# A change to a kernel

A Trainium2 kernel in raw Bass. Each change is traced through the code before it is run; then its result is given, and at the end why.

## The inputs

From the reference program:

~~~python
kernel_name = 'mk_flamingo_gated_d4_seqx_r8_6dfb48'
~~~

The reference program's inputs, by name, type and shape:

~~~text
x: float32 [4, 512, 128]
ctx_1024: float32 [4, 77, 128]
mask_Bx1xSxS2_if1: int32 [4, 1, 512, 77]
mask_BxS2_bk0: bool [4, 77]
g_xattn: float32 [4]
g_ffn: float32 [4]
L0_xattn_qkv_w: float32 [384, 128]
L0_xattn_qkv_b: float32 [384]
L0_xattn_sa_out_w: float32 [128, 128]
L0_xattn_sa_out_b: float32 [128]
L0_xattn_in_proj_w: float32 [384, 128]
L0_xattn_in_proj_b: float32 [384]
L0_xattn_mha_out_w: float32 [128, 128]
L0_xattn_mha_out_b: float32 [128]
L0_xattn_lin1_w: float32 [512, 128]
L0_xattn_lin1_b: float32 [512]
L0_xattn_lin2_w: float32 [128, 512]
L0_xattn_lin2_b: float32 [128]
L0_xattn_ln1_g: float32 [128]
L0_xattn_ln1_b: float32 [128]
L0_xattn_ln2_g: float32 [128]
L0_xattn_ln2_b: float32 [128]
L0_xattn_ln3_g: float32 [128]
L0_xattn_ln3_b: float32 [128]
L0_ffn_gate_w: float32 [16, 128]
L0_ffn_gate_b: float32 [16]
L0_ffn_We1: float32 [16, 128, 64]
L0_ffn_be1: float32 [16, 64]
L0_ffn_We2: float32 [16, 64, 128]
L0_ffn_be2: float32 [16, 128]
L0_ffn_We3: float32 [16, 128, 64]
L0_ffn_be3: float32 [16, 64]
L0_ffn_ws1: float32 [128, 128]
L0_ffn_bs1: float32 [128]
L0_ffn_ws2: float32 [128, 128]
L0_ffn_bs2: float32 [128]
L0_ffn_ws3: float32 [128, 128]
L0_ffn_bs3: float32 [128]
L1_xattn_Wv: float32 [8, 8]
L1_xattn_Wk: float32 [8, 8]
L1_xattn_Wq: float32 [8, 8]
L1_xattn_Wo: float32 [128, 128]
L1_xattn_bo: float32 [128]
L1_ffn_gate_w: float32 [8, 128]
L1_ffn_gate_b: float32 [8]
L1_ffn_W1: float32 [8, 128, 512]
L1_ffn_b1: float32 [8, 512]
L1_ffn_W2: float32 [8, 512, 128]
L1_ffn_b2: float32 [8, 128]
L2_xattn_ln_x_w: float32 [128]
L2_xattn_ln_x_b: float32 [128]
L2_xattn_ln_l_w: float32 [128]
L2_xattn_ln_l_b: float32 [128]
L2_xattn_Wq: float32 [128, 512]
L2_xattn_Wkv: float32 [128, 1024]
L2_xattn_q_scale: float32 [64]
L2_xattn_k_scale: float32 [64]
L2_xattn_Wo: float32 [512, 128]
L2_xattn_ln_o_w: float32 [128]
L2_xattn_ln_o_b: float32 [128]
L2_ffn_gate_w: float32 [8, 128]
L2_ffn_expert_bias: float32 [8]
L2_ffn_w1: float32 [8, 128, 352]
L2_ffn_w2: float32 [8, 352, 128]
L2_ffn_w3: float32 [8, 128, 352]
L3_xattn_Wq1: float32 [128, 128]
L3_xattn_Wk1: float32 [128, 128]
L3_xattn_Wv1: float32 [128, 128]
L3_xattn_Wq2: float32 [128, 128]
L3_xattn_Wk2: float32 [128, 128]
L3_xattn_Wv2: float32 [128, 128]
L3_xattn_fc1_w: float32 [128, 128]
L3_xattn_fc1_b: float32 [128]
L3_xattn_fc2_w: float32 [128, 128]
L3_xattn_fc2_b: float32 [128]
L3_xattn_ln1_g: float32 [128]
L3_xattn_ln1_b: float32 [128]
L3_xattn_ln2_g: float32 [128]
L3_xattn_ln2_b: float32 [128]
L3_xattn_ln3_g: float32 [128]
L3_xattn_ln3_b: float32 [128]
L3_ffn_W_fc: float32 [512, 128]
L3_ffn_b_fc: float32 [512]
L3_ffn_A_fc: float32 [16, 128]
L3_ffn_B_fc: float32 [512, 16]
L3_ffn_W_proj: float32 [128, 512]
L3_ffn_b_proj: float32 [128]
L3_ffn_A_proj: float32 [16, 512]
L3_ffn_B_proj: float32 [128, 16]
~~~

## The kernel

This version passes the check below. Parts that the changes do not touch are left out, as marked.

~~~python
from contextlib import ExitStack
import concourse.bass as bass
from concourse import mybir
F32 = mybir.dt.float32
I32 = mybir.dt.int32
U8 = mybir.dt.uint8
U16 = mybir.dt.uint16
BF16 = mybir.dt.bfloat16
ALU = mybir.AluOpType
ACT = mybir.ActivationFunctionType
AX = mybir.AxisListType
P = 128
# ... lines 13 to 49 left out
def flamingo_kernel(nc, x, ctx_t, ctx_k, attn_mask, key_mask, gates, blocks, cols, rows, consts, picks, gate16, be2, l1_gate, l2_gate, We1, We2, We3, W1, W2, w1, w2, w3,
                    A_fc, B_fc, A_proj, B_proj, out):
    with ExitStack() as ctx:
        def sb(name, shape, dt=F32):
            return ctx.enter_context(nc.sbuf_tensor(name, shape, dt))
# ... lines 55 to 73 left out
        l1w2_sb = sb("l1w2_sb", [P, 8, 4, P])
        l2w1_sb = sb("l2w1_sb", [P, 8, HID])
        l2w3_sb = sb("l2w3_sb", [P, 8, HID])
        l2w2_sb = sb("l2w2_sb", [P, 8, 3, P])
        gates_sb = sb("gates_sb", [P, 8])
        tg_sb = sb("tg_sb", [P, 8])
        gb_sb = sb("gb_sb", [P, 8])
        half_sb = sb("half_sb", [P, 16])
        carry_sb = sb("carry_sb", [P, 16])
        lora_sb = sb("lora_sb", [16, 2, 512 + P])
        def blk(name):
            return blocks_sb[:, BLOCKS.index(name), :]
        def col(name):
            i = COLS.index(name)
            return cols_sb[:, i:i + 1]
        def const(name):
            a, b = CONST_AT[name]
            return consts_sb[:, a:b]
        ident = const("ident")
        def expert_pick(e):
            return picks_sb[0:24, P + e:P + e + 1].bitcast(BF16).to_broadcast([24, P])
        def pair_pick(p):
            return picks_sb[0:48, P + 8 + p * P:P + 8 + (p + 1) * P].bitcast(BF16)
        XT = [sb(f"XT{j}", [P, T]) for j in range(J)]
        FA = [sb(f"FA{j}", [P, T]) for j in range(J)]
        FB = [sb(f"FB{j}", [P, T]) for j in range(J)]
        FC = [sb(f"FC{j}", [P, T]) for j in range(J)]
        XN = [sb(f"XN{j}", [P, NT, P]) for j in range(J)]
        ctxT = [sb(f"ctxT{j}", [P, S2]) for j in range(J)]
        stats = [sb(f"stats{j}", [P, NT, 6]) for j in range(J)]
# ... lines 104 to 109 stand in the diff
            a = arena[0:rows_, used[0]:used[0] + n]
            used[0] += n
            assert used[0] <= 15104, used[0]
            return a
        ctx_tok = [sb(f"ctx_tok{j}", [S2, P]) for j in range(J)]
        key_ok = [sb(f"key_ok{j}", [S2, 1], U8) for j in range(J)]
        loaded = sem("loaded")
        loaded_l0_moe = sem("loaded_l0_moe")
        loaded_later = sem("loaded_later")
        inputs = sem("inputs")
        outputs = sem("outputs")
        chain_d = sem("vector_chain")
        chain_a = sem("scalar_chain")
        chain_p = sem("pool_chain")
        pass_done = sem("pass_done")
        cleared = sem("cleared")
        setup_done = sem("setup_done")
        setup_pe = sem("setup_pe")
        setup_act = sem("setup_act")
        setup_pool = sem("setup_pool")
        per_pass = []
        def psem(name):
            per_pass.append(sem(name))
            return per_pass[-1]
        norm_in = psem("norm_in")
        norm_var = psem("norm_var")
        norm_eps = psem("norm_eps")
        norm_rstd = psem("norm_rstd")
        norm_xn = psem("norm_xn")
        norm_out = psem("norm_out")
        norm_T = psem("norm_T")
        norm = Order(*NORMS)
        class Chain:
            def __init__(self, eng, s):
                self.eng, self.s, self.n = eng, s, 0
            def tag(self, ins):
                ins.then_inc(self.s, 1)
                self.n += 1
            def settle(self):
                if self.n:
                    self.eng.wait_ge(self.s, self.n)
# ... lines 151 to 156 stand in the diff
            return last
        def pe_keep_warm(dst, n):
            for _ in range(n):
                nc.tensor.matmul(dst, picks_sb[:, 0:P].bitcast(BF16), picks_sb[:, 0:T].bitcast(BF16),
                                 start=True, stop=True)
        def pe_norm_in(pe, name, j, src):
            pe_turn(pe, src, bank(j, 3)).then_inc(norm_in, 1)
            if j == J - 1:
                pe_keep_warm(bank(j, 2), 12)
        def pe_norm_out(pe, name, j):
            pe.wait_ge(norm_xn, norm(name, j))
            pe_turn(pe, XN[j][:, :, :].rearrange("p t f -> p (t f)"), bank(j, 2)).then_inc(norm_out, 1)
        def dve_norm(dve, ch, name):
            for j in range(J):
                dve.wait_ge(norm_in, norm(name, j))
                for t in range(NT):
                    ch.tag(nc.vector.bn_stats(stats[j][:, t, :], bank(j, 3)[:, t * P:(t + 1) * P]))
                ch.settle()
                for t in range(NT):
                    last = nc.vector.bn_aggr(mv[j][:, t, :], stats[j][:, t, :])
                last.then_inc(norm_var, 1)
            for j in range(J):
                dve.wait_ge(norm_rstd, norm(name, j))
                for t in range(NT):
                    last = nc.vector.tensor_scalar(XN[j][:, t, :], bank(j, 3)[:, t * P:(t + 1) * P],
                                                   mv[j][:, t, 0:1], rstd[j][:, t:t + 1],
                                                   ALU.subtract, ALU.mult)
                last.then_inc(norm_xn, 1)
        def pool_norm(pool, name):
# ... lines 186 to 287 left out
        def att_act(act, layer, scale):
            units, base = att_units[layer], att_base[layer]
            def exps(n):
                u = base + n
                act.wait_ge(att_centred, u + 1)
                nc.scalar.activation(weights[u % 3], weights[u % 3], ACT.Exp, scale=scale).then_inc(att_exps, 1)
# ... lines 294 to 377 left out
            for j in range(J):
                pe.wait_ge(l0_act, l0_a("ca", j))
                nc.tensor.matmul(bank(j, 2), blk("l0_mo"), FC[j][:, :], start=True, stop=True).then_inc(l0_prod, 1)
            for j in range(J):
                pe.wait_ge(l0_dve, l0_d("r2", j))
                pe_norm_in(pe, "l0_2", j, FB[j][:, :])
            for j in range(J):
                pe_norm_out(pe, "l0_2", j)
            for j in range(J):
                pe.wait_ge(norm_T, norm("l0_2", j))
                for c in range(4):
                    last = nc.tensor.matmul(bank(j, c), blk(f"l0_up{c}"), FA[j][:, :], start=True, stop=True)
                last.then_inc(l0_prod, 1)
            for j in range(J):
                pe.wait_ge(l0_act, l0_a("up", j))
                for c in range(4):
                    last = nc.tensor.matmul(bank(j, 0), blk(f"l0_down{c}"), hidden[j][:, c * T:(c + 1) * T],
                                            start=(c == 0), stop=(c == 3))
                last.then_inc(l0_prod, 1)
            for j in range(J):
                pe.wait_ge(l0_dve, l0_d("r3", j))
                pe_norm_in(pe, "l0_3", j, FB[j][:, :])
            for j in range(J):
                pe_norm_out(pe, "l0_3", j)
        def l0_attn_act(act):
            for j in range(J):
                act.wait_ge(l0_prod, l0_p("kv", j))
                nc.scalar.activation(k_feat[j], bank(j, 0)[:, 0:S2], ACT.Identity, bias=col("l0_bk"))\
                    .then_inc(l0_act, 1)
            act_norm(act, "l0_in", FA)
# ... lines 408 to 413 stand in the diff
                nc.scalar.activation(FB[j][:, :], bank(j, 3), ACT.Identity, bias=col("l0_bq")).then_inc(l0_act, 1)
            att_act(act, "l0", 0.25)
            for j in range(J):
                act.wait_ge(att_pv, att_halves("l0"))
                nc.scalar.activation(FC[j][:, :], psum[:, 6 + j, :], ACT.Identity, bias=col("l0_bmv")).then_inc(l0_act, 1)
            act_norm(act, "l0_2", FA, "ln2_g", "ln2_b")
            for j in range(J):
                act.wait_ge(l0_prod, l0_p("up", j))
                for c in range(4):
                    last = nc.scalar.activation(hidden[j][:, c * T:(c + 1) * T], bank(j, c), ACT.Relu,
                                                bias=col(f"l0_bup{c}"))
                last.then_inc(l0_act, 1)
            act_norm(act, "l0_3", FA, "ln3_g", "ln3_b")
        def l0_attn_dve(dve, ch):
            dve_norm(dve, ch, "l0_in")
            for j in range(J):
                dve.wait_ge(l0_prod, l0_p("sa", j))
                nc.vector.scalar_tensor_tensor(FC[j][:, :], bank(j, 2), col("l0_bo"), FA[j][:, :],
                                               ALU.add, ALU.add).then_inc(l0_dve, 1)
            for j in range(J):
                dve.wait_ge(l0_act, l0_a("k", j))
                dve.wait_ge(att_zeros, 1)
                nc.vector.tensor_copy(head_blocks(j, 16), bank(j, 1)[0:S2, 0:P].rearrange("p (h d) -> p h d", d=16))\
                    .then_inc(att_values, 1)
                nc.vector.tensor_tensor(k_heads[j][:, 0:HU * S2].rearrange("p (h s) -> p h s", s=S2),
                                        k_feat[j].unsqueeze(1).to_broadcast([P, HU, S2]),
                                        const("heads16").unsqueeze(2).to_broadcast([P, HU, S2]), ALU.mult)\
                    .then_inc(l0_dve, 1)
            dve_norm(dve, ch, "l0_1")
# ... lines 443 to 482 left out
        def route_exp(act, name):
            n = 16 if name == "l0" else 8
            if name == "l1":
                for j in range(J):
                    act.wait_ge(route_e, route(name, j))
                    nc.scalar.activation(logit[j][:, :, 0:n], logit[j][:, :, 0:n], ACT.Exp).then_inc(route_x, 1)
            else:
                act.wait_ge(route_e, route(name, J - 1))
                nc.scalar.activation(both_logit[:, :, 0:n], both_logit[:, :, 0:n], ACT.Exp).then_inc(route_x, J)
# ... lines 492 to 570 left out
        def l0_moe_pe(pe):
# ... lines 572 to 588 left out
                if v == L0_EARLY:
                    for i in range(J):
                        pe.wait_ge(l0m_route, i + 1)
                        pe_turn_combine(pe, bank(i, 2), i, 16).then_inc(l0m_prod, 1)
                if v >= J:
                    pe.wait_ge(l0m_pair, v - J + 1)
                products(p, j).then_inc(l0m_early, 1)
            for j in range(J):
                pe.wait_ge(l0m_mid, len(l0m_ahead) - J + j + 1)
                nc.tensor.matmul(bank(j, 3), blk("l0_s2"), m0_hid[j], start=True, stop=False).then_inc(l0m_back, 1)
            def front(u):
                p, j = l0m_units[u]
                if u < J:
                    pe.wait_ge(l0m_ct, j + 1)
                else:
                    pe.wait_ge(l0m_hid, u - J + 1)
                last = nc.tensor.matmul(bank(j, 2), pair_pick(p), combine_t[j], start=True, stop=True)
                if u >= L0_EARLY:
                    last = products(p, j)
                last.then_inc(l0m_front, 1)
            def back(u):
                p, j = l0m_units[u]
                pe.wait_ge(l0m_hid, u + 1)
                nc.tensor.matmul(bank(j, 3), we2_sb[:, p, :], m0_hid[j], start=False, stop=(p == PAIRS - 1))\
                    .then_inc(l0m_back, 1)
            for u in range(len(l0m_units)):
                front(u)
                if u < J:
                    nc.tensor.matmul(bank(u, 3), be2_sb[:, :], combine_f[u], start=False, stop=False)
                if u >= 1:
# ... lines 619 to 626 stand in the diff
                        act.wait_ge(l0m_prod, l0m_p("turn", i))
                        nc.scalar.activation(combine_f[i], turned(bank(i, 2), 16), ACT.Copy)
                        nc.scalar.activation(combine_t[i], turned(bank(i, 2), 16), ACT.Copy).then_inc(l0m_ct, 1)
                act.wait_ge(l0m_early, v + 1)
                if v >= J:
                    act.wait_ge(l0m_mid, v - J + 1)
                nc.scalar.activation(m0_gate[j], bank(j, 0), ACT.Silu, bias=col(f"be1_{p}" if p < PAIRS else "bs1"))
                nc.scalar.activation(m0_lin[j], bank(j, 1), ACT.Identity,
                                     bias=col(f"be3_{p}" if p < PAIRS else "bs3")).then_inc(l0m_pair, 1)
            for u, (p, j) in enumerate(l0m_units):
                if u >= L0_EARLY:
                    act.wait_ge(l0m_front, u + 1)
                    act.wait_ge(l0m_hid, u - J + 1)
                    nc.scalar.activation(m0_gate[j], bank(j, 0), ACT.Silu, bias=col(f"be1_{p}")).then_inc(l0m_silu, 1)
            for j in range(J):
                act.wait_ge(l0m_back, len(l0m_units) + j + 1)
                nc.scalar.activation(FB[j][:, :], bank(j, 3), ACT.Identity, bias=col("bs2")).then_inc(l0m_y, 1)
        def l0_moe_dve(dve, ch):
            dve_norm(dve, ch, "l0_moe")
            dve.wait_ge(l0m_prod, l0m_p("gate", J - 1))
            route_centre_both(ch, "l0", 2, 16)
            route_softmax(dve, ch, "l0", None, 16)
            sc, s16 = both_score[:, :, :], both_score[:, :, :].rearrange("p t (g i) -> p (t g) i", i=4)
            ch.link(nc.vector.tensor_tensor(sc, both_logit[:, :, :],
                                            rows_sb[:, 0:16].unsqueeze(1).to_broadcast([P, JT, 16]), ALU.add))
            ps = pair_sums.rearrange("p (g k) -> p g k", k=6)
            ch.tag(nc.vector.tensor_tensor(ps[:, :, 0:3], s16[:, :, 0:3], s16[:, :, 1:4], ALU.add))
            ch.tag(nc.vector.tensor_tensor(ps[:, :, 3:5], s16[:, :, 0:2], s16[:, :, 2:4], ALU.add))
            ch.link(nc.vector.tensor_tensor(ps[:, :, 5:6], s16[:, :, 0:1], s16[:, :, 3:4], ALU.add))
            ch.link(nc.vector.tensor_reduce(group_sc, ps, AX.X, ALU.max))
# ... lines 657 to 689 left out
                pool.wait_ge(l0m_pair, v + 1)
                dst = m0_early[v] if p < PAIRS else m0_hid[j]
                nc.gpsimd.tensor_tensor(dst, m0_gate[j], m0_lin[j], ALU.mult).then_inc(l0m_mid, 1)
        l1_prod = psem("l1_prod")
        l1_p = Order("kv", "q", "o")
        l1_act = psem("l1_act")
        l1_a = Order("k", "q", "ca", "y")
        l1_dve = psem("l1_dve")
        def l1_attn_pe(pe):
            for j in range(J):
                pe.wait_ge(x_new, x_blk("l0_moe", j))
                pe_norm_in(pe, "l1_in", j, XT[j][:, :])
            pe.wait_ge(loaded_later, 16 * len(LATER_LOADS))
            for j in range(J):
                nc.tensor.matmul(bank(j, 0)[:, 0:S2], blk("l1_k"), ctxT[j][:, :], start=True, stop=True)
                nc.tensor.matmul(bank(j, 1)[0:S2, 0:P], ctxT[j][:, :], blk("l1_v"), start=True, stop=True)\
                    .then_inc(l1_prod, 1)
            for j in range(J):
                pe_norm_out(pe, "l1_in", j)
            for j in range(J):
                pe.wait_ge(norm_T, norm("l1_in", j))
                nc.tensor.matmul(bank(j, 3), blk("l1_q"), FA[j][:, :], start=True, stop=True).then_inc(l1_prod, 1)
            pe.wait_ge(l1_act, l1_a("q", J - 1))
            pe.wait_ge(l1_dve, J)
            att_pe(pe, "l1", FB)
            for j in range(J):
                pe.wait_ge(l1_act, l1_a("ca", j))
                nc.tensor.matmul(bank(j, 2), blk("l1_o"), FC[j][:, :], start=True, stop=True).then_inc(l1_prod, 1)
        def l1_attn_act(act):
# ... lines 719 to 724 stand in the diff
                nc.scalar.activation(FB[j][:, :], bank(j, 3), ACT.Copy).then_inc(l1_act, 1)
            att_act(act, "l1", 1.0 / float(P) ** 0.5)
            for j in range(J):
                act.wait_ge(att_pv, att_halves("l1"))
                nc.scalar.activation(FC[j][:, :], psum[:, 6 + j, :], ACT.Copy).then_inc(l1_act, 1)
            for j in range(J):
                act.wait_ge(l1_prod, l1_p("o", j))
                nc.scalar.activation(FA[j][:, :], bank(j, 2), ACT.Identity, bias=col("l1_bo")).then_inc(l1_act, 1)
        def l1_attn_dve(dve, ch):
            for j in range(J):
                dve.wait_ge(l1_act, l1_a("k", j))
                dve.wait_ge(att_zeros, 2)
                nc.vector.tensor_copy(head_blocks(j, 8), bank(j, 1)[0:S2, 0:P].rearrange("p (h d) -> p h d", d=8))\
                    .then_inc(att_values, 1)
                ch.tag(nc.vector.tensor_scalar(blocked[j], mask_in[j], 0.0, -1e20, ALU.is_equal, ALU.mult))
                nc.vector.tensor_tensor(k_heads[j].rearrange("p (h s) -> p h s", s=S2),
                                        k_feat[j].unsqueeze(1).to_broadcast([P, 16, S2]),
                                        const("heads8").unsqueeze(2).to_broadcast([P, 16, S2]), ALU.mult)\
                    .then_inc(l1_dve, 1)
            dve_norm(dve, ch, "l1_in")
            att_dve(dve, ch, "l1")
            for j in range(J):
                dve.wait_ge(l1_act, l1_a("y", j))
                nc.vector.scalar_tensor_tensor(XT[j][:, :], FA[j][:, :], tg_sb[:, 1:2], XT[j][:, :],
                                               ALU.mult, ALU.add).then_inc(x_new, 1)
        def l1_attn_pool(pool):
            pool_norm(pool, "l1_in")
            att_pool(pool, "l1")
        E8 = 8
# ... lines 754 to 771 left out
        before = [sb(f"before{j}", [P, 2, NT + 1, E8]) for j in range(J)]
        def route_bank(j):
            return psum[:, 4 + j, :]
        def l1_moe_pe(pe):
# ... lines 776 to 805 left out
                        pe.wait_ge(l1m_sum, u - 1)
                    last = spread(u)
                last.then_inc(l1m_front, 1)
            def back(u):
                e, j = e8_units[u]
                pe.wait_ge(l1m_act, u + 1)
                if u >= EARLY + 2:
                    pe.wait_ge(l1m_sum, u - 1)
                elif u >= 2:
                    pe.wait_ge(l1m_early, u - 1)
                for c in range(4):
                    last = nc.tensor.matmul(psum[:, 6 + u % 2, :], l1w2_sb[:, e, c, :],
                                            m1_hid[u % 2][:, c * T:(c + 1) * T], start=(c == 0), stop=(c == 3))
                last.then_inc(l1m_back, 1)
            for u in range(len(e8_units)):
                front(u)
                if u >= 1:
                    back(u - 1)
                if u == 1:
                    for j in range(J):
                        counts(j)
                elif u == 2:
                    for j in range(J):
                        turn(j)
                    pe.wait_ge(l1m_ct, J)
                    for v in range(2):
                        spread(v).then_inc(l1m_spread, 1)
                elif u == 3:
                    for v in range(2, 4):
                        pe.wait_ge(l1m_sum, v - 1)
# ... lines 836 to 841 stand in the diff
                act.wait_ge(l1m_front, u + 1)
                if u >= 2:
                    act.wait_ge(l1m_back, u - 1)
                for c in range(4):
                    last = nc.scalar.activation(m1_hid[u % 2][:, c * T:(c + 1) * T], psum[:, c, :], ACT.Relu,
                                                bias=col(f"l1_b1_{e}_{c}"))
                if u >= EARLY:
                    if u >= EARLY + 2:
                        act.wait_ge(l1m_sum, u - 1)
                    last = nc.scalar.activation(m1_w[u % 2], psum[:, 4 + u % 2, :], ACT.Copy)
                last.then_inc(l1m_act, 1)
                if 1 <= u <= EARLY:
                    act.wait_ge(l1m_back, u)
                    nc.scalar.activation(m1_out[u - 1], psum[:, 6 + (u - 1) % 2, :], ACT.Identity,
                                         bias=col(f"l1_b2_{e8_units[u - 1][0]}")).then_inc(l1m_early, 1)
                if u == 2:
                    for i in range(J):
                        act.wait_ge(l1m_prod, l1m_p("turn", i))
                        nc.scalar.activation(combine_t[i][0:3 * E8, :], turned(route_bank(i), E8), ACT.Copy).then_inc(l1m_ct, 1)
        def l1_moe_dve(dve, ch):
            dve_norm(dve, ch, "l1_moe")
            for j in range(J):
                dve.wait_ge(l1m_prod, l1m_p("gate", j))
                route_centre(ch, "l1", j, route_bank(j)[:, 0:NT * E8].rearrange("p (t e) -> p t e", e=E8), E8,
                             rows_sb[:, 16:24])
            for j in range(J):
                route_softmax(dve, ch, "l1", j, E8)
                sc = score[j][:, :, 0:E8]
                ch.link(nc.vector.tensor_copy(sc, logit[j][:, :, 0:E8]))
                first_max(ch, sc, chosen[j][:, 0, :, 0:E8], route_max[j][:, :], const("first8"), E8, NT)
# ... lines 872 to 907 left out
                else:
                    dve.wait_ge(l1m_back, u + 1)
                    ins = nc.vector.scalar_tensor_tensor(dst, psum[:, 6 + u % 2, :], col(f"l1_b2_{e}"), m1_w[u % 2],
                                                         ALU.add, ALU.mult)
                if e > 0:
                    ch.link(ins)
                    ins = nc.vector.tensor_tensor(FB[j][:, :], FB[j][:, :], m1_part[u % 2], ALU.add)
                ins.then_inc(l1m_sum, 1)
            for j in range(J):
                dve.wait_ge(l1m_sum, len(e8_units))
                nc.vector.scalar_tensor_tensor(XT[j][:, :], FB[j][:, :], tg_sb[:, 5:6], XT[j][:, :],
                                               ALU.mult, ALU.add).then_inc(x_new, 1)
        def l1_moe_pool(pool):
            pool_norm(pool, "l1_moe")
            for j in range(J):
                pool.wait_ge(cn_var, j + 1)
                nc.gpsimd.tensor_tensor(ctx_rstd[j][:, :], ctx_var[j][:, :], half_sb[0:S2, 0:1], ALU.pow)\
                    .then_inc(cn_rstd, 1)
        L2H, KC = 8, 5
        HD = 64
        used[0] = 0
        v_wide = take(KC * L2H * P).rearrange("p (k h n) -> p k h n", k=KC, h=L2H)
        k_t = take(4 * (T + S2)).rearrange("p (c n) -> p c n", c=4)
        k_sq = [take(T) for _ in range(2)]
        q_tok = take(4 * T).rearrange("p (t n) -> p t n", t=NT)
        o_t = q_tok
        q_t = take(4 * T).rearrange("p (c n) -> p c n", c=4)
        p_t = [take(T) for _ in range(3)]
        q_sq = p_t[0:2]
# ... lines 937 to 943 stand in the diff
        qk_scale = sb("qk_scale", [P, 1])
        qk_most = sb("qk_most", [P, 1])
        shift = sb("shift", [P, 1])
        shift_ctx = [sb(f"shift_ctx{j}", [S2, 1]) for j in range(J)]
        ctx_stats = [sb(f"ctx_stats{j}", [S2, 6]) for j in range(J)]
        ctx_mv = [sb(f"ctx_mv{j}", [S2, 2]) for j in range(J)]
        ctx_var = [sb(f"ctx_var{j}", [S2, 1]) for j in range(J)]
        ctx_rstd = [sb(f"ctx_rstd{j}", [S2, 1]) for j in range(J)]
        cn_var = psem("cn_var")
        cn_rstd = psem("cn_rstd")
        cn_xn = psem("cn_xn")
        cn_out = psem("cn_out")
        cn_T = psem("cn_T")
        l2_ones = psem("l2_ones")
        l2_q = psem("l2_q")
        l2_qsq = psem("l2_qsq")
        l2_qred = psem("l2_qred")
        l2_qroot = psem("l2_qroot")
        l2_qn = psem("l2_qn")
        l2_qturn = psem("l2_qturn")
        l2_qt = psem("l2_qt")
        l2_k = psem("l2_k")
        l2_kact = psem("l2_kact")
        l2_kc = psem("l2_kc")
        l2_kcact = psem("l2_kcact")
        l2_klen = psem("l2_klen")
        l2_kroot = psem("l2_kroot")
        l2_kscale = psem("l2_kscale")
        l2_v = psem("l2_v")
# ... lines 973 to 1073 left out
                    if kc == 4:
                        pe.wait_ge(l2_vw, KC * j + 3)
                    values(kc, V_BANKS[kc])
                for n in range(2, NU + 2):
                    if n < NU:
                        scores(n)
                    if n >= 2:
                        weighted(n - 2)
                    if n % (2 * KC) == 3 and n >= 4 * KC:
                        project(j, n // (2 * KC) - 2)
                project(j, 2)
                if j + 1 < J:
                    pe.wait_ge(l2_e, NU * (j + 1))
                    queries(j + 1)
                project(j, 3).then_inc(l2_y, 1)
            for j in range(J):
                pe.wait_ge(l2_yT, J)
                pe_norm_in(pe, "l2_out", j, FA[j][:, :])
            for j in range(J):
                pe_norm_out(pe, "l2_out", j)
        def l2_attn_act(act):
            for j in range(J):
                act.wait_ge(cn_out, j + 1)
                nc.scalar.activation(kv_ctx[j][:, :], bank(j, 1)[:, 0:S2], ACT.Identity, bias=col("l2_xb"),
                                     scale=col("l2_xg")).then_inc(cn_T, 1)
            act_norm(act, "l2_in", FA)
            act_norm(act, "l2_lat", FB, "l2_lg", "l2_lb")
            def squares(j):
                for t in range(NT):
                    act.wait_ge(l2_q, NT * j + t + 1)
# ... lines 1104 to 1109 stand in the diff
                    if c == 1:
                        act.wait_ge(l2_qred, NT * (j + 1))
                        nc.scalar.activation(q_inv[:, :, :], q_len[:, :, :], ACT.Sqrt).then_inc(l2_qroot, 1)
                    act.wait_ge(l2_k, 4 * j + c + 1)
                    if c >= 2:
                        act.wait_ge(l2_klen, 4 * j + c - 1)
                    nc.scalar.activation(k_t[:, c, 0:T], psum[:, 4 + c % 2, :], ACT.Identity, scale=qk_scale[:, :])
                    nc.scalar.activation(k_sq[c % 2], psum[:, 4 + c % 2, :], ACT.Square).then_inc(l2_kact, 1)
                    if c == 0:
                        act.wait_ge(l2_kc, j + 1)
                        nc.scalar.activation(k_t[:, :, T:T + S2], psum[:, 6, 0:4 * S2].rearrange("p (c s) -> p c s", s=S2),
                                             ACT.Identity, scale=qk_scale[:, :])
                        nc.scalar.activation(k_sq_ctx, psum[:, 6, 0:4 * S2], ACT.Square).then_inc(l2_kcact, 1)
                act.wait_ge(l2_klen, 4 * (j + 1))
                nc.scalar.activation(k_inv[:, 0:4, :], psum[:, 7, 0:32].rearrange("p (k h) -> p k h", h=8), ACT.Sqrt,
# ... lines 1125 to 1131 stand in the diff
                    k = key_rows(kc)
                    act.wait_ge(l2_s, NU * j + n + 1)
                    if n >= 3:
                        act.wait_ge(l2_o, NU * j + n - 2)
                    elif n < 2:
                        act.wait_ge(l2_qred, NT * (j + 1))
                    nc.scalar.activation(p_t[n % 3][0:k, :], psum[0:k, n % 4, :], ACT.Exp,
                                         bias=shift[:, :] if kc < 4 else shift_ctx[j][:, :],
                                         scale=k_inv[0:k, kc, h:h + 1]).then_inc(l2_e, 1)
                if j + 1 < J:
                    act.wait_ge(l2_o, NU * (j + 1))
                    squares(j + 1)
                act.wait_ge(l2_y, j + 1)
                nc.scalar.activation(FA[j][:, :], psum[:, 6, :], ACT.Copy).then_inc(l2_yT, 1)
            act_norm(act, "l2_out", FB, "l2_og", "l2_ob")
        def context_norm_begin(dve, ch):
            for j in range(J):
                ch.link(nc.vector.bn_stats(ctx_stats[j][:, :], ctx_tok[j][:, :]))
                ch.link(nc.vector.bn_aggr(ctx_mv[j][:, :], ctx_stats[j][:, :]))
                ch.tag(nc.vector.tensor_scalar(shift_ctx[j][:, :], key_ok[j][:, :], 0.0, LOW, ALU.is_equal, ALU.mult))
                nc.vector.tensor_scalar(ctx_var[j][:, :], ctx_mv[j][:, 1:2], EPS, None, ALU.add).then_inc(cn_var, 1)
                ch.settle()
                ch.tag(nc.vector.tensor_tensor(shift_ctx[j][:, :], shift_ctx[j][:, :], shift[0:S2, :], ALU.add))
        def context_norm_end(dve):
            for j in range(J):
                dve.wait_ge(cn_rstd, j + 1)
                nc.vector.tensor_scalar(ctx_tok[j][:, :], ctx_tok[j][:, :], ctx_mv[j][:, 0:1], ctx_rstd[j][:, :],
                                        ALU.subtract, ALU.mult).then_inc(cn_xn, 1)
        def l2_attn_dve(dve, ch):
            dve_norm(dve, ch, "l2_in")
# ... lines 1162 to 1233 left out
        def l2_moe_pe(pe):
# ... lines 1235 to 1250 left out
                    pe.wait_ge(l2m_x, u - 1)
                nc.tensor.matmul(psum[:, 4 + u % 2, :], expert_pick(e), combine_t[j][0:3 * E8, :],
                                 start=True, stop=True).then_inc(l2m_w, 1)
            def front(n):
                u, c = n // HC, n % HC
                e, j = e8_units[u]
                m = hid_rows(c)
                if c == 0:
                    pe.wait_ge(l2m_x, u + 1)
                if n >= 2:
                    pe.wait_ge(l2m_hid, n - 1)
                at = slice(c * P, c * P + m)
                b = 2 * (n % 2)
                nc.tensor.matmul(psum[0:m, b, :], l2w1_sb[:, e, at], m2_x[u % 2], start=True, stop=True)
                nc.tensor.matmul(psum[0:m, b + 1, :], l2w3_sb[:, e, at], m2_x[u % 2], start=True, stop=True)\
                    .then_inc(l2m_front, 1)
            def back(n):
                u, c = n // HC, n % HC
                e, j = e8_units[u]
                m = hid_rows(c)
                pe.wait_ge(l2m_hid, n + 1)
                nc.tensor.matmul(psum[:, 6 + j, :], l2w2_sb[0:m, e, c, :], m2_hid[n % 2][0:m, :],
                                 start=(e == 0 and c == 0), stop=(e == E8 - 1 and c == HC - 1)).then_inc(l2m_back, 1)
            units = len(e8_units)
            spread(0)
            for n in range(units * HC):
                front(n)
                if n % HC == 1 and n // HC + 1 < units:
                    spread(n // HC + 1)
                if n >= 1:
# ... lines 1281 to 1288 stand in the diff
            for n in range(len(e8_units) * HC):
                m = hid_rows(n % HC)
                act.wait_ge(l2m_front, n + 1)
                if n >= 2:
                    act.wait_ge(l2m_hid, n - 1)
                nc.scalar.activation(m2_silu[n % 2][0:m, :], psum[0:m, 2 * (n % 2), :], ACT.Silu).then_inc(l2m_silu, 1)
        def l2_moe_dve(dve, ch):
            dve_norm(dve, ch, "l2_moe")
            dve.wait_ge(l2m_prod, l2m_p("gate", J - 1))
            route_centre_both(ch, "l2", 0, E8)
            route_softmax(dve, ch, "l2", None, E8)
            sc = both_score[:, :, 0:E8]
            ch.link(nc.vector.tensor_tensor(sc, both_logit[:, :, 0:E8],
                                            rows_sb[:, 24:32].unsqueeze(1).to_broadcast([P, JT, E8]), ALU.add))
            choose_two(ch, sc, E8, const("first8"))
            combine_two(ch, E8).then_inc(l2m_route, J)
            units = len(e8_units)
            def scale_input(u):
                e, j = e8_units[u]
                dve.wait_ge(l2m_w, u + 1)
                if u >= 2:
                    dve.wait_ge(l2m_front, HC * (u - 1))
                nc.vector.tensor_tensor(m2_x[u % 2], psum[:, 4 + u % 2, :], FA[j][:, :], ALU.mult).then_inc(l2m_x, 1)
            scale_input(0)
            for n in range(units * HC):
                m = hid_rows(n % HC)
                if n % HC == 1 and n // HC + 1 < units:
                    scale_input(n // HC + 1)
                dve.wait_ge(l2m_silu, n + 1)
                if n >= 2:
# ... lines 1319 to 1426 left out
                    last = nc.tensor.matmul(bank(j, 3)[:, t * S2:(t + 1) * S2], FB[j][:, t * P:(t + 1) * P], k2[j],
                                            start=True, stop=True)
                last.then_inc(l3_prod, 1)
            for j in range(J):
                pe.wait_ge(l3_dve, l3_d("w2", j))
                for t in range(NT):
                    last = nc.tensor.transpose(bank(j, 0)[0:S2, t * P:(t + 1) * P], e2[j][:, t, :], ident)
                last.then_inc(l3_prod, 1)
            for j in range(J):
                pe.wait_ge(l3_act, l3_a("turn2", j))
                nc.tensor.matmul(bank(j, 1), v2[j], p2[j], start=True, stop=True).then_inc(l3_prod, 1)
            for j in range(J):
                pe.wait_ge(l3_dve, l3_d("r2", j))
                pe_norm_in(pe, "l3_2", j, FB[j][:, :])
            for j in range(J):
                pe_norm_out(pe, "l3_2", j)
            for j in range(J):
                pe.wait_ge(norm_T, norm("l3_2", j))
                nc.tensor.matmul(bank(j, 0), blk("l3_f1"), FA[j][:, :], start=True, stop=True).then_inc(l3_prod, 1)
            for j in range(J):
                pe.wait_ge(l3_act, l3_a("f1", j))
                nc.tensor.matmul(bank(j, 1), blk("l3_f2"), FC[j][:, :], start=True, stop=True).then_inc(l3_prod, 1)
            for j in range(J):
                pe.wait_ge(l3_dve, l3_d("r3", j))
                pe_norm_in(pe, "l3_3", j, FB[j][:, :])
            for j in range(J):
                pe_norm_out(pe, "l3_3", j)
        def l3_attn_act(act):
            for j in range(J):
# ... lines 1456 to 1461 stand in the diff
                nc.scalar.activation(FB[j][:, :], bank(j, 0), ACT.Copy)
                nc.scalar.activation(FC[j][:, :], bank(j, 1), ACT.Copy).then_inc(l3_act, 1)
            for j in range(J):
                act.wait_ge(l3_prod, l3_p("v", j))
                nc.scalar.activation(v1[j].rearrange("p t n -> p (t n)"), bank(j, 3), ACT.Copy).then_inc(l3_act, 1)
            for u, (j, t) in enumerate(s3_units):
                k = (t + 1) * P
                act.wait_ge(s3_max, u + 1)
                nc.scalar.activation(s3_e[u % 3][:, 0:k], s3_e[u % 3][:, 0:k], ACT.Exp, bias=s3_m[u % 3],
                                     scale=INV_SQRT8, accum_out=s3_sum[u % 3]).then_inc(s3_exp, 1)
                if u >= 1:
                    move3(act, u - 1)
            move3(act, len(s3_units) - 1)
            act_norm(act, "l3_1", FA, "l3_n1g", "l3_n1b")
            for j in range(J):
                act.wait_ge(l3_prod, l3_p("q2", j))
                nc.scalar.activation(FB[j][:, :], bank(j, 0), ACT.Copy).then_inc(l3_act, 1)
            for j in range(J):
                act.wait_ge(l3_dve, l3_d("e2", j))
                nc.scalar.activation(e2[j], e2[j], ACT.Exp, scale=INV_SQRT8).then_inc(l3_act, 1)
            for j in range(J):
                act.wait_ge(l3_prod, l3_p("turn2", j))
                nc.scalar.activation(p2[j], bank(j, 0)[0:S2, :], ACT.Copy).then_inc(l3_act, 1)
            act_norm(act, "l3_2", FA, "l3_n2g", "l3_n2b")
            for j in range(J):
                act.wait_ge(l3_prod, l3_p("f1", j))
                nc.scalar.activation(FC[j][:, :], bank(j, 0), ACT.Relu, bias=col("l3_b1")).then_inc(l3_act, 1)
            act_norm(act, "l3_3", FA, "l3_n3g", "l3_n3b")
        def move3(act, u):
# ... lines 1491 to 1552 left out
                                               ALU.add, ALU.add).then_inc(l3_dve, 1)
            dve_norm(dve, ch, "l3_3")
            for j in range(J):
                dve.wait_ge(norm_T, norm("l3_3", j))
                nc.vector.scalar_tensor_tensor(XT[j][:, :], FA[j][:, :], tg_sb[:, 3:4], XT[j][:, :],
                                               ALU.mult, ALU.add).then_inc(x_new, 1)
        def l3_attn_pool(pool):
            for name in ("l3_in", "l3_1", "l3_2", "l3_3"):
                pool_norm(pool, name)
        l3f_prod = psem("l3f_prod")
        l3f_p = Order("up", "down")
        l3f_act = psem("l3f_act")
        l3f_a = Order("up", "y")
        used[0] = 0
        hidden3 = [take(4 * T) for _ in range(J)]
        def l3_ffn_pe(pe):
            for j in range(J):
                pe.wait_ge(x_new, x_blk("l3_attn", j))
                pe_norm_in(pe, "l3_ffn", j, XT[j][:, :])
            for j in range(J):
                pe_norm_out(pe, "l3_ffn", j)
            for j in range(J):
                pe.wait_ge(norm_T, norm("l3_ffn", j))
                for c in range(4):
                    last = nc.tensor.matmul(bank(j, c), blk(f"l3_up{c}"), FA[j][:, :], start=True, stop=True)
                last.then_inc(l3f_prod, 1)
            for j in range(J):
                pe.wait_ge(l3f_act, l3f_a("up", j))
                for c in range(4):
                    last = nc.tensor.matmul(bank(j, 0), blk(f"l3_down{c}"), hidden3[j][:, c * T:(c + 1) * T],
# ... lines 1583 to 1588 stand in the diff
                for c in range(4):
                    last = nc.scalar.activation(hidden3[j][:, c * T:(c + 1) * T], bank(j, c), ACT.Gelu,
                                                bias=col(f"l3_bfc{c}"))
                last.then_inc(l3f_act, 1)
            for j in range(J):
                act.wait_ge(l3f_prod, l3f_p("down", j))
                nc.scalar.activation(FB[j][:, :], bank(j, 0), ACT.Identity, bias=col("l3_bproj")).then_inc(l3f_act, 1)
        def l3_ffn_dve(dve, ch):
            dve_norm(dve, ch, "l3_ffn")
            for j in range(J):
                dve.wait_ge(l3f_act, l3f_a("y", j))
                nc.vector.scalar_tensor_tensor(FC[j][:, :], FB[j][:, :], tg_sb[:, 7:8], XT[j][:, :],
                                               ALU.mult, ALU.add).then_inc(x_new, 1)
        def l3_ffn_pool(pool):
            pool_norm(pool, "l3_ffn")
        quant_most = sem("quant_most")
        quant_all = sem("quant_all")
        quant_lora = sem("quant_lora")
        quant = sb("quant", [P, 2, 4])
        ROUND = 1.5 * 2.0 ** 23
        def quant_w(n):
            return blk4(("l3_up0", "l3_down0")[n])
        def quant_pe(pe):
            nc.tensor.matmul(psum[:, 0, :], lora_sb[:, 0, 0:P], lora_sb[:, 1, 0:512], start=True, stop=True)
            for c in range(4):
                last = nc.tensor.matmul(psum[:, 1, c * P:(c + 1) * P], lora_sb[:, 0, P + c * P:2 * P + c * P],
                                        lora_sb[:, 1, 512:512 + P], start=True, stop=True)
            last.then_inc(quant_lora, 1)
        def quant_pool(pool):
            pool.wait_ge(quant_most, 2)
# ... lines 1619 to 1647 left out
        FIRST_LOADS = [
            (gates_sb[:, :], gates), (picks_sb[:, :], picks), (cols_sb[:, :], cols), (rows_sb[:, :], rows), (consts_sb[:, :], consts),
# ... lines 1650 to 1736 left out
        def _(act):
            act.wait_ge(loaded, 16 * len(FIRST_LOADS))
            nc.scalar.activation(tg_sb[:, :], gates_sb[:, :], ACT.Tanh).then_inc(setup_act, 1)
# ... lines 1740 to 1748 left out
        def _(dve):
# ... lines 1750 to 1754 left out
            nc.vector.tensor_scalar(shift[:, :], qk_most[:, :], -8.0, None, ALU.mult).then_inc(setup_done, 1)
# ... lines 1756 to 1847 left out
~~~

## The check

Each version is built for the chip and then run in the instruction-level simulator with its race detector on. The run must end, and the outputs must be finite and agree with the reference within bounds. A version can fail by a data race, a semaphore race, a deadlock, NaN or inf, wrong values, a read of memory that it has not written, or a refusal by the build. The simulator fills memory that was never written with NaN and refuses most reads of bytes that still belong to an earlier tile. The race detector takes semaphore waits and drains, with what follows from them, as order. Queue order serves between TensorE's matmuls and transposes, except in the row-tile case below; on another engine it does not order a compute instruction's write after an earlier compute instruction's read, whatever the distance. It also counts as data races, when nothing orders them, two engines on one PSUM bank and 32-partition quadrant, reads included; two matmuls from different row tiles of one tiling mode into one bank and quadrant; and two Pool instructions in which different Q7 cores both read or both write the same 16 partitions, the cores being counted from each operand's start partition. A wait on an engine's compute instruction covers its earlier compute instructions. Most reads of SBUF or PSUM bytes last written under another tensor's name are refused, padding included.

## Change 1, to the kernel above

~~~diff
--- before.py
+++ after.py
@@ -104,6 +104,7 @@
         mv = [sb(f"mv{j}", [P, NT, 2]) for j in range(J)]
         var = [sb(f"var{j}", [P, NT]) for j in range(J)]
         rstd = [sb(f"rstd{j}", [P, NT]) for j in range(J)]
+        table_sb = sb("table_sb", [P, 1])
         arena = sb("arena", [P, 15104])
         used = [0]
         def take(n, rows_=P):
@@ -151,6 +152,8 @@
             def link(self, ins):
                 self.tag(ins)
                 self.settle()
+        def act_table(func):
+            nc.scalar.activation(table_sb[:, :], gates_sb[:, 0:1], func)
         def pe_turn(pe, src, dst):
             for t in range(NT):
                 last = nc.tensor.transpose(dst[:, t * P:(t + 1) * P], src[:, t * P:(t + 1) * P], ident)
@@ -408,6 +411,7 @@
             for j in range(J):
                 act.wait_ge(l0_prod, l0_p("v", j))
                 nc.scalar.activation(FB[j][:, :], bank(j, 3), ACT.Identity, bias=col("l0_bv")).then_inc(l0_act, 1)
+            act_table(ACT.Exp)
             act_norm(act, "l0_1", FA, "ln1_g", "ln1_b")
             for j in range(J):
                 act.wait_ge(l0_prod, l0_p("q", j))
@@ -619,8 +623,10 @@
                     back(u - 1)
             back(len(l0m_units) - 1)
         def l0_moe_act(act):
+            act_table(ACT.Exp)
             act_norm(act, "l0_moe", FA)
             route_exp(act, "l0")
+            act_table(ACT.Silu)
             for v, (p, j) in enumerate(l0m_ahead):
                 if v == L0_EARLY:
                     for i in range(J):
@@ -719,6 +725,7 @@
             for j in range(J):
                 act.wait_ge(l1_prod, l1_p("kv", j))
                 nc.scalar.activation(k_feat[j], bank(j, 0)[:, 0:S2], ACT.Copy).then_inc(l1_act, 1)
+            act_table(ACT.Exp)
             act_norm(act, "l1_in", FA)
             for j in range(J):
                 act.wait_ge(l1_prod, l1_p("q", j))
@@ -836,6 +843,7 @@
                         spread(v).then_inc(l1m_spread, 1)
             back(len(e8_units) - 1)
         def l1_moe_act(act):
+            act_table(ACT.Exp)
             act_norm(act, "l1_moe", FA)
             route_exp(act, "l1")
             for u, (e, j) in enumerate(e8_units):
@@ -937,7 +945,6 @@
         recip = take(T)
         k_sq_ctx = recip[:, 0:4 * S2]
         kv_ctx = [sb(f"kv_ctx{j}", [P, S2]) for j in range(J)]
-        table_sb = sb("table_sb", [P, 1])
         q_len = sb("q_len", [P, NT, L2H])
         q_inv = sb("q_inv", [P, NT, L2H])
         k_inv = sb("k_inv", [P, KC, L2H])
@@ -1104,6 +1111,7 @@
                     if t >= 2:
                         act.wait_ge(l2_qred, NT * j + t - 1)
                     nc.scalar.activation(q_sq[t % 2], psum[:, t, :], ACT.Square).then_inc(l2_qsq, 1)
+            act_table(ACT.Sqrt)
             squares(0)
             for j in range(J):
                 for c in range(4):
@@ -1125,7 +1133,7 @@
                                      scale=1.0 / 64.0)
                 nc.scalar.activation(k_inv[0:S2, 4, :], psum[0:S2, 7, 32:40], ACT.Sqrt, scale=1.0 / 64.0)\
                     .then_inc(l2_kroot, 1)
-                nc.scalar.activation(table_sb[:, :], shift[:, :], ACT.Exp)
+                act_table(ACT.Exp)
                 act.wait_ge(l2_kscale, j + 1)
                 for n in range(NU):
                     h, kc = n // KC, n % KC
@@ -1281,8 +1289,10 @@
                     back(n - 1)
             back(units * HC - 1)
         def l2_moe_act(act):
+            act_table(ACT.Exp)
             act_norm(act, "l2_moe", FA)
             route_exp(act, "l2")
+            act_table(ACT.Silu)
             for j in range(J):
                 act.wait_ge(l2m_prod, l2m_p("turn", j))
                 nc.scalar.activation(combine_t[j][0:3 * E8, :], turned(bank(j, 1), E8), ACT.Copy).then_inc(l2m_ct, 1)
@@ -1456,6 +1466,7 @@
                 act.wait_ge(l3_prod, l3_p("kv2", j))
                 nc.scalar.activation(k2[j], bank(j, 0)[:, 0:S2], ACT.Copy)
                 nc.scalar.activation(v2[j], bank(j, 0)[0:S2, P:2 * P], ACT.Copy).then_inc(l3_act, 1)
+            act_table(ACT.Exp)
             act_norm(act, "l3_in", FA)
             for j in range(J):
                 act.wait_ge(l3_prod, l3_p("qk", j))
@@ -1583,6 +1594,7 @@
                                             start=(c == 0), stop=(c == 3))
                 last.then_inc(l3f_prod, 1)
         def l3_ffn_act(act):
+            act_table(ACT.Gelu)
             act_norm(act, "l3_ffn", FA)
             for j in range(J):
                 act.wait_ge(l3f_prod, l3f_p("up", j))
~~~

### Trace

1. The hunks, in order.
- `table_sb`, `[P, 1]` F32, is allocated just before `arena`.
- A helper `act_table(func)` is added. It is one ScalarE activation that reads `gates_sb[:, 0:1]` and writes `table_sb[:, :]`, with no semaphore.
- `act_table(ACT.Exp)` goes in l0 attention, before `act_norm(act, "l0_1", ...)`.
- `l0_moe_act` gets Exp at its head and Silu after `route_exp`.
- `l1_attn_act` gets Exp before `act_norm(act, "l1_in", FA)`.
- `l1_moe_act` gets Exp at its head.
- The old `table_sb` allocation is removed.
- `l2_attn_act` gets Sqrt before `squares(0)`.
- The old Exp from `shift` in `l2_attn_act` becomes `act_table(ACT.Exp)`.
- `l2_moe_act` gets Exp at its head and Silu after `route_exp`.
- `l3_attn_act` gets Exp before `act_norm(act, "l3_in", FA)`.
- `l3_ffn_act` gets Gelu at its head.
- No PSUM bank, wait or increment changes.

2. Space and names. One `[P, 1]` tensor moves from after `recip` to before `arena`, so the total does not grow. The name is still defined once. `gates_sb` is allocated earlier (`gates_sb = sb("gates_sb", [P, 8])`), so the helper closes over two existing tensors. `arena` keeps its size, and every `take` offset is relative to `arena`, so no other index moves. This closes.

3. Operand legality. The helper reads SBUF `[128, 1]` F32 and writes SBUF `[128, 1]` F32, both from partition 0. The functions are Exp, Silu, Sqrt and Gelu; all four are already used here, for instance `ACT.Gelu` in `l3_ffn_act` and `ACT.Sqrt` on `q_len`. ScalarE reads and writes SBUF. Nothing here is illegal.

4. Is `gates_sb` written before the first helper read? Its load is `(gates_sb[:, :], gates)` in `FIRST_LOADS`. The ScalarE setup has `act.wait_ge(loaded, 16 * len(FIRST_LOADS))` and then reads all of `gates_sb` for `tg_sb`. The Trainium skill's DMA page says that only the full count shows that all data has landed, and this wait covers every first load. The helpers come later on the same engine, so column 0 is present under its own name on all 128 partitions. The printed lines show no later writer of `gates_sb`, and two reads do not conflict.

5. Does the unsynchronised write of `table_sb` race with a reader? Every printed use of `table_sb` is a write: the helper and the replaced line. Writes remain to be compared with each other, since ScalarE's next activation need not wait for the last.

6. The closest pair is `l0_moe_act`: Exp, then Silu after the norm and `route_exp`. `route_exp(act, "l0")` waits `route_e` for `J - 1`. The DVE first waits `l0m_p("gate", J - 1)` and then centres the logits. The gate product depends on the norm output, which ScalarE produces after the Exp helper and signals. A wait on an engine's compute instruction covers its earlier compute instructions, so the return through PE and DVE orders the Exp helper's write before Silu's. The bodies of `act_norm` and of the gate matmul are left out, but the `norm_T` waits in the printed PE code show that signal in the other blocks. `l2_moe_act` has the same shape: norm, `l2m_p("gate", J - 1)`, `route_e`, then Silu.

7. The l2 helpers. Sqrt comes before `squares(0)`. The first Exp, for j = 0, follows waits on `l2_qred`, `l2_k` and `l2_klen` up to 4. `l2_kact` is raised after Sqrt, and for c = 2 the act waits `l2_klen` for 1, a value made from the squares. That is a return trip past Sqrt. For j = 1 the Exp follows `act.wait_ge(l2_o, NU * (j + 1))` at the end of j = 0, and the weighted products use `p_t`, written after the first Exp. With KC = 5 and L2H = 8, NU is probably 40, though its line is left out; either way all units of j = 0 are covered. Ordered.

8. The remaining pairs within one pass.
- l0 attention Exp to l0 MoE Exp: between them stand `l0_prod` "q", `att_pv` and "up", each following ScalarE results.
- l0 MoE Silu to l1 Exp: the waits on `l0m_early`, `l0m_front` and `l0m_back` lie between; `m0_hid` depends on ScalarE's `m0_gate` after Silu.
- l1 Exp to l1 MoE Exp: "q", attention and "o" lie between.
- l1 MoE Exp to l2 Sqrt: the `l1m_back` waits follow `m1_hid`.
- l2 Exp to l2 MoE Exp: `l2_y` for j + 1 follows the weighted products.
- l2 MoE Silu to l3 Exp: `l2m_hid` follows `m2_silu`.
- l3 Exp to Gelu: many `l3_prod` waits.

Each later helper has a round trip in front of it.

9. The replaced Exp formerly read `shift`, written by DVE at setup. Dropping that read removes a dependency and no wait: `act.wait_ge(l2_kscale, j + 1)` stays just below, and `shift` is still read as the bias of the exps.

10. Do the helpers disturb their neighbours? At each place the next instruction has its own wait or touches another tensor. `table_sb` and `gates_sb[:, 0:1]` overlap neither `FA`, `FB`, `m0_gate` nor any bank. A semaphore race or a cycle would need a new wait or increment, and there is none.

11. Are the values finite? Exp, Silu and Gelu of a moderate gate are finite. Sqrt of a negative gate would give NaN in `table_sb`. The drawn value of gate column 0 comes from `setup_inputs`, whose body is left out. If it is zero or positive, nothing is non-finite. If it is negative, a NaN in `table_sb`, which no printed line reads, would reach no output, but a check before the output could still object. The suspicion stays open as a possibility.

12. Do the table switches change results? The Trainium skill's ScalarE page says that the back end puts a table load before every activation that needs one, so a dummy activation affects only when loads occur. Real activations keep their function, scale and bias.

13. Weighing. Races, hangs, space and uninitialised reads close. The riskiest new access is the Sqrt helper's read of `gates_sb[:, 0:1]`: its presence is closed by `act.wait_ge(loaded, 16 * len(FIRST_LOADS))`, while its sign is not shown. The forecast is a pass, with NaN on the way as the main alternative.

Verdict before the run: it passes the check (chance of passing: 80 in 100).

### Result

The version passed the check.

## Why change 1 passed

A near version read memory that it had not written, or went out of bounds:

~~~text
RuntimeError: Attempt to read data for sbuf tensor table_sb (id: 49) accessed memory that's uninitialized
~~~

From that version to this one:

~~~diff
--- before.py
+++ after.py
@@ -154,5 +154,5 @@
                 self.settle()
         def act_table(func):
-            nc.scalar.activation(table_sb[:, :], table_sb[:, :], func)
+            nc.scalar.activation(table_sb[:, :], gates_sb[:, 0:1], func)
         def pe_turn(pe, src, dst):
             for t in range(NT):
~~~

The easiest place to break is the operand that each `act_table` call reads. The value is unused, but the instruction still reads its input. The check's rule, a read of memory never written fails, decides the case.

The near version read `table_sb[:, :]`. Every printed use of that tensor otherwise only writes it, so the first helper call read unwritten bytes. The message names `table_sb` and "uninitialized", which pins the differing line.

This version reads `gates_sb[:, 0:1]`. It is filled by `(gates_sb[:, :], gates)` in `FIRST_LOADS`. The ScalarE setup waits with `act.wait_ge(loaded, 16 * len(FIRST_LOADS))` before it reads all of `gates_sb` for `tg_sb`. The helpers are likely issued after that on the same engine; the lines that place the passes are left out.

The repeated writes to `table_sb` have no reader in the printed code, and between consecutive helpers ScalarE waits on work that depends on its own later results, such as `route_e`, `l2_klen` or `att_pv`. The old line's read of `shift` went away without taking a wait with it.

On a chip. No chip run of this version is shown, and a pass in the simulator leaves that open.

The trace in hindsight. Step 4 decided it: it asked who writes the helper's input before the first read, and closed it with the `loaded` wait. Steps 5 to 8 closed the write-to-write order within one pass.



Step 6 rested on the left-out bodies of `act_norm` and the gate matmul. Step 7 gave "NU is probably 40" as a guess, and the argument did not need it. Step 11's doubt is settled only for the check: the Sqrt helper raised no failure. Whether the gate's sign or the unread result explains that is not shown.

To carry over. When a dummy activation is added only to load a table, check that its input is written, under its own name and behind a full wait, before the first call, even though its result is never read.
